# A change to a kernel

A Trainium2 kernel in raw Bass. Each change is traced through the code before it is run; then its result is given, and at the end why.

## The inputs

From the reference program:

~~~python
kernel_name = 'mk_adaln_d2_jaxref_r8_8c1278'
~~~

The reference program's inputs, by name, type and shape:

~~~text
L0_attn_x: float32 [8, 256, 128]
L0_attn_W_dkv: float32 [128, 32]
L0_attn_W_uk: float32 [32, 512]
L0_attn_W_uv: float32 [32, 512]
L0_attn_W_dq: float32 [128, 64]
L0_attn_W_uq: float32 [64, 512]
L0_attn_W_qr: float32 [64, 256]
L0_attn_W_kr: float32 [128, 32]
L0_attn_W_out: float32 [512, 128]
L0_attn_idx_wq: float32 [128, 256]
L0_attn_idx_wk: float32 [128, 64]
L0_attn_idx_w: float32 [4]
L0_attn_raw_delta: float32 [16]
L0_ffn_wqkv: float32 [2, 128, 1536]
L0_ffn_q_scale: float32 [2, 64]
L0_ffn_k_scale: float32 [2, 64]
L0_ffn_wo: float32 [2, 512, 128]
L0_ffn_ln_g: float32 [2, 128]
L0_ffn_ln_b: float32 [2, 128]
L0_ffn_w1: float32 [2, 128, 682]
L0_ffn_b1: float32 [2, 682]
L0_ffn_w2: float32 [2, 341, 128]
L0_ffn_b2: float32 [2, 128]
L0_c: float32 [8, 128]
L0_wmod: float32 [128, 768]
L1_attn_W_qkv: float32 [384, 128]
L1_attn_b_qkv: float32 [384]
L1_attn_W_out: float32 [128, 128]
L1_attn_b_out: float32 [128]
L1_ffn_gate_w: float32 [16, 128]
L1_ffn_expert_bias: float32 [16]
L1_ffn_w_gate: float32 [16, 128, 128]
L1_ffn_w_up: float32 [16, 128, 128]
L1_ffn_w_down: float32 [16, 128, 128]
L1_ffn_shared_gate_w: float32 [128, 128]
L1_ffn_shared_up_w: float32 [128, 128]
L1_ffn_shared_down_w: float32 [128, 128]
L1_c: float32 [8, 128]
L1_wmod: float32 [128, 768]
~~~

## The kernel

This version passes the check below. Parts that the changes do not touch are left out, as marked.

~~~python
import collections
import math
from contextlib import ExitStack
import numpy as np
import concourse.bass as bass
from concourse import mybir
F32 = mybir.dt.float32
BF16 = mybir.dt.bfloat16
U32 = mybir.dt.uint32
ALU = mybir.AluOpType
ACT = mybir.ActivationFunctionType
AX = mybir.AxisListType
P = 128
B, L, D = 8, 256, 128
NS = 2
ROUNDS = B // NS
NT = L // P
H, DH, DR, DC, DQ = 8, 64, 32, 32, 64
# ... lines 19 to 39 left out
PACKED_LOADS = 2
LN_AND_EXP = "natural_log_exp_and_others"
LN_SHIFT = 65536.0
def shape_constants():
# ... lines 44 to 49 left out
    ang = np.stack([turned, pos, pos]).astype(f)[:, :, None] * theta
    ang = ang.reshape(3, 2, P, DR // 2).transpose(2, 0, 1, 3).reshape(P, 6, DR // 2).astype(np.float64)
# ... lines 52 to 65 left out
    sign = np.concatenate([-np.ones(DH // 2), np.ones(DH // 2)])
# ... lines 67 to 100 left out
def slot_order():
    where = [0.0, LAG]
    left = [[(name, us) for r in range(ROUNDS) for name, us in SLOTS] for s in range(NS)]
    gathered = 0
    order = []
    while any(left):
        ready = [s for s in range(NS) if left[s]]
        can = []
        for s in ready:
            name = left[s][0][0]
            turn = gathered % NS == s
            if name == "F9" and not turn:
                continue
            can.append(s)
        s = min(can, key=lambda i: where[i])
        name, us = left[s].pop(0)
        if name == "G7":
            gathered += 1
            where[1 - s] = where[1 - s] if left[1 - s] and left[1 - s][0][0] != "F9" else max(where[1 - s], where[s])
        where[s] += us
        order.append((s, name))
    return order
# ... lines 123 to 159 left out
        self.sig, self.s, self.r, self.sent = sig, s, 0, collections.Counter()
# ... lines 161 to 176 left out
class Steps:
    def __init__(self, eng, sem):
        self.eng, self.sem, self.n = eng, sem, 0
    def mark(self, ins):
        ins.then_inc(self.sem, 1)
        self.n += 1
        return self.n
    def wait(self, n=None):
        self.eng.wait_ge(self.sem, self.n if n is None else n)
    def link(self, ins):
        self.mark(ins)
        self.wait()
ARENA = 12320
class Views:
    def __init__(self, base):
        def part(first, n, rows=P):
            return base[0:rows, first:first + n]
        def three(first, a, n, rows=P):
            return part(first, a * n, rows).rearrange("p (a n) -> p a n", a=a)
        def four(first, a, c, n, rows=P):
# ... lines 197 to 248 left out
        self.tmp = four(9632, 2, NT, D)
        self.routes = four(10144, 6, NT, E1)
        self.x_tok = three(11296, NT, D)
def program(nc, A, out, idx_scratch, score_scratch):
    ctx = ExitStack()
    with ctx:
        def sb(name, shape, dt=F32):
            return ctx.enter_context(nc.sbuf_tensor(name, shape, dt))
        sems = {}
        def sig(name):
# ... lines 259 to 275 stand in the diff
            axes = "abc"[:len(PACKED[name])]
            return view.rearrange(f"p ({' '.join(axes)}) -> p {' '.join(axes)}", **dict(zip(axes, PACKED[name])))
        ident = packed("ident")
        mask_i = packed("mask_i")
        source = packed("source")
        cT = packed("cT")
        w_kv = packed("w_kv")
# ... lines 283 to 289 stand in the diff
        ln_gb = packed("ln_gb")
        w1 = weight("w1", [P, 2, 2 * HID], late_loads)
        b1 = packed("b1")
        w2 = weight("w2", [P, 2, 3, D], late_loads)
        b2 = packed("b2")
        w1q = packed("w1q")
        w1k = packed("w1k")
        b1q = packed("b1q")
        b1k = packed("b1k")
# ... lines 299 to 301 left out
        b1v = packed("b1v")
        w1o_rows = packed("w1o_rows")
        b1o = packed("b1o")
        gate_w = packed("gate_w")
        e_bias = sb("e_bias", [P, E1])
        experts = sb("w_experts", [P, 3, E1 + 1, P])
        for i in range(3):
            late_loads.append((experts[:, i, :, :], A["experts"][:, i, :, :]))
        arena = [sb(f"arena{s}", [P, ARENA]) for s in range(NS)]
        mem = [Views(a) for a in arena]
        idxb = sb("idxb", [P, GT * RANKS], BF16)
# ... lines 313 to 322 stand in the diff
        qk_scale = qk_scale.rearrange("p (l n) -> p l n", l=2)
        rope_cos, rope_sin = (t.rearrange("p (i n) -> p i n", i=6) for t in (rope_cos, rope_sin))
# ... lines 325 to 338 stand in the diff
        center_mat = sb("center_mat", [P, P])
        eps_col = sb("eps_col", [P, 1])
        one_col = sb("one_col", [P, 1])
        shift_col = sb("shift_col", [P, 1])
        modT = sb("modT", [P, 12, B])
        ropeC = sb("ropeC", [P, 6, DR])
        ropeS = sb("ropeS", [P, 6, DR])
        rank_tab = sb("rank_tab", [GF, RANKS])
        xtab = sb("xtab", [P, 2, 2, 4 * DH])
        w_vo = sb("w_vo", [P, H, D])
        w_vo4 = sb("w_vo4", [P, 2, D])
# ... lines 350 to 358 left out
        ps = ctx.enter_context(nc.psum_tensor("ps", [P, 8, 512], F32))
# ... lines 360 to 365 left out
        def bc(ap, axis, n):
            v = ap.unsqueeze(axis)
            shape = list(v.shape)
            shape[axis] = n
            return v.broadcast_to(shape)
# ... lines 371 to 375 left out
        def sync_stream(sp, s):
# ... lines 377 to 379 left out
            for r in range(ROUNDS):
                b = NS * r + s
                of.r = r
                for name, _ in SLOTS:
                    if name == "F8":
                        sp.wait_ge(*at("top_ready", 1))
                        first = LW * RANKS
# ... lines 387 to 390 left out
                    if name == "F9":
                        last = before_in_gather(s, r)
                        if last is not None:
                            sp.wait_ge(*Signals(sig, last[0]).at("gather_mm", 12, last[1]))
                        sp.wait_ge(*at("idx_saved", 32))
                        sp.dma_start(idxb[:, :], idx_scratch[s:s + 1, :].to_broadcast([P, GT * RANKS]))\
                          .then_inc(sig(f"idx_spread{s}"), 16)
                    if name in ("G3", "G5", "G7"):
                        n = ("G3", "G5", "G7").index(name)
                        sp.wait_ge(*at("gsc_ready", n + 1))
                        to = score_scratch[s, n, :].rearrange("(m q c) -> q m c", q=4, c=512)
                        sp.dma_start(to, m.gsc[:, n, :]).then_inc(sig(f"gsc_saved{s}"), 16)
                    if name in ("G4", "G6", "A0"):
                        n = ("G4", "G6", "A0").index(name)
                        T, p0 = (0, LW) if n == 0 else (1, LW * (n - 1))
                        sp.wait_ge(*at("gsc_saved", 16 * (n + 1)))
                        if n == 0 and r > 0:
                            sp.wait_ge(*at("y_stored", 0))
                        for t in range(GP):
                            own = score_scratch[s, n, :].rearrange("(t h g u r) -> t u g h r", t=GP, h=H, g=16, u=GP)
                            sp.dma_start(m.probs_a[T][p0 + t:p0 + LW:GP, :, keys(T):], own[t, t]).then_inc(sig(f"gsc_back{T}{s}"), 16)
                    if name in ("A2", "A4"):
                        T = (0, 1)[name == "A4"]
                        sp.wait_ge(*at("u_prob", 2 * T + 2))
                        for n in ([0] if T == 0 else [1, 2]):
                            p0 = LW if n == 0 else LW * (n - 1)
                            for t in range(GP):
                                src = m.probs_a[T][p0 + t:p0 + LW:GP, :, keys(T):]
                                sp.dma_start(m.xg[:, n, RANKS * t:RANKS * t + RANKS], src).then_inc(sig(f"xg_loaded{s}"), 16)
                    if name == "E0" and r + 1 < ROUNDS:
                        sp.wait_ge(*at("x_pv", 2))
                        src = A["x"][b + NS, :, :].rearrange("(t p) d -> p t d", p=P)
                        sp.dma_start(m.x_tok, src).then_inc(sig(f"x_loaded{s}"), 16)
                    if name == "E6":
                        sp.wait_ge(*at("y_ready", 1))
                        sp.dma_start(out[b, :, :].rearrange("(t p) d -> p t d", p=P), m.y).then_inc(sig(f"y_stored{s}"), 16)
# ... lines 427 to 440 stand in the diff
            for s, name in slot_order():
                assert next(streams[s]) == name
            for s in range(NS):
                sp.wait_ge(sig(f"y_stored{s}"), 16 * ROUNDS)
        def tensor_stream(pe, s):
            m, bank = mem[s], banks(s)
# ... lines 447 to 449 left out
            def ln_center(n, src):
                mm(bank[1][:, 0:L], center_mat[:, :], src, start=True, stop=True).then_inc(*one("ln_center"))
            def ln_var(n):
                pe.wait_ge(*at("ln_squared", n + 1))
                mm(bank[2][:, 0:L], mean_mat[:, :], m.sq, start=True, stop=True).then_inc(*one("ln_var"))
            def gather(p):
# ... lines 456 to 463 left out
                for g in (2 * p, 2 * p + 1):
                    part = slice(512 * (g % 4), 512 * (g % 4) + 512)
# ... lines 466 to 600 left out
            def expert_ups(i):
                for j, e in enumerate(experts_of(i)):
                    to = bank[1] if i == 0 else bank[2 + j // 2]
# ... lines 604 to 606 left out
            def expert_downs(i):
                pe.wait_ge(*at("e_hidden", 1 if i == 0 else 2 * i + 1))
                for j, e in enumerate(experts_of(i)):
                    for k in range(NT):
                        last = mm(bank[2 + j // 2][:, 256 * (j % 2) + P * k:256 * (j % 2) + P * k + P],
                                  m.moe_h[:, L * j + P * k:L * j + P * k + P], experts[:, 2, e, :], start=True, stop=True)
                    if j % 2 or i == 0:
                        last.then_inc(*one("e_down"))
            for r in range(ROUNDS):
# ... lines 616 to 621 stand in the diff
                    last = pe.transpose(bank[0][:, cols(k)], m.x_tok[:, k, :], ident[:, :])
                last.then_inc(*one("x_turned"))
                yield "F0"
                pe.wait_ge(*at("xT_copied", 1))
# ... lines 626 to 643 left out
                mm(bank[3][0:DQ, L:], w_dq[:, :], m.hT, start=True, stop=True).then_inc(*one("a_proj"))
                yield "F1"
                pe.wait_ge(*at("a_copied", 2))
                for T in range(2):
                    n, c0 = (LW, 0) if T == 0 else (WMAX, P)
                    for i in range(2):
                        for j in range(2):
                            rows_ = slice(DH * j, DH * j + DH)
                            last = mm(bank[j][:, c0 + n * i:c0 + n * i + n], m.qi[rows_, L * (i + 1) + P * T:L * (i + 1) + P * T + P],
                                      m.qi[rows_, 0:n], start=True, stop=True)
# ... lines 654 to 659 stand in the diff
                for k in range(NT):
                    last = pe.transpose(bank[2][:, cols(k)], m.ka[:, k, :, :].rearrange("p s n -> p (s n)"), ident[:, :])
                last.then_inc(*one("ka_turned"))
# ... lines 663 to 666 left out
                mm(bank[3], m.cqT[:, cols(1)], w_q2[:, :], start=True, stop=True).then_inc(*one("q2_mm"))
# ... lines 668 to 684 left out
                for i in range(6):
# ... lines 686 to 690 left out
                    if i >= 2:
                        att_values(i - 2)
                    if 0 < i < 5:
                        u = i - 1
                        turn_probs(0, u, m.probs_a[u // 2][:, 4 * (u % 2):4 * (u % 2) + 4, :], m.tail_a[u % 2])
                    yield f"A{i}"
                pe.wait_ge(*at("xg_loaded", 192))
                for n in range(3):
                    last = pe.transpose(bank[2][:, cols(n)], m.xg[:, n, :], ident[:, :])
                last.then_inc(*one("xg_turned"))
                pe.wait_ge(*at("u_out", 4))
                for i in range(2):
                    last = mm(bank[0][:, L:], w_vo4[:, i, :], m.oTa[:, i, :], start=(i == 0), stop=(i == 1))
# ... lines 704 to 725 left out
                for l in range(2):
# ... lines 727 to 772 left out
                    for c in range(3):
                        n, c0 = HC[c], P * c
                        to = bank[0][:, L * c:L * c + L] if c < 2 else bank[1][0:n, 0:L]
# ... lines 776 to 778 left out
                    for c in range(3):
                        n, c0 = HC[c], P * c
                        to = bank[3][:, L * c:L * c + L] if c < 2 else bank[2][0:n, 0:L]
# ... lines 782 to 806 left out
                for v in range(4):
                    G, T = v // 2, v % 2
# ... lines 809 to 873 left out
                mm(bank[3][:, 3 * P:], bc(modT[:, 11, b], 1, P), ident[:, :], start=True, stop=True).then_inc(*one("route_mm"))
# ... lines 875 to 890 left out
                        expert_ups(i)
                    yield f"E{i}"
                yield "E6"
# ... lines 894 to 922 stand in the diff
            of = Signals(sig, s)
            at, one = of.at, of.one
            def copy(dst, src):
                return act.activation(dst, src, ACT.Copy)
# ... lines 927 to 929 left out
            def ln_rstd(n):
                act.wait_ge(*at("ln_var", n + 1))
                st.link(act.activation(m.rstd, bank[2][:, 0:L], ACT.Ln, bias=eps_col[:, :]))
                act.activation(m.rstd, m.rstd, ACT.Exp, scale=-0.5).then_inc(*one("ln_rstd"))
            def split_copy(i, src, n):
                if n > 0:
                    act.wait_ge(*at("kv_split", n))
                copy(m.kv_part[i], src).then_inc(*one("kv_split"))
            def query_parts(k):
# ... lines 939 to 952 left out
                copy(m.qb[:, :, 0:DC], lat).then_inc(*one("q_latent"))
            def queries_out(k):
# ... lines 955 to 957 left out
                for i in range(2):
                    src = bank[1 + i][0:GF, :].rearrange("p (h t) -> p t h", h=4)[:, p0:P, :]
                    ins = copy(m.qbT[:, t0:t1, 4 * i:4 * i + 4], src)
                ins.then_inc(*one("qb_copied"))
            def gathered_out(n):
# ... lines 963 to 965 left out
                copy(m.gathT[:, 16 * n:16 * n + 16, :], bank[3].rearrange("p (j c) -> p j c", c=DC)).then_inc(*one("gathT_ready"))
# ... lines 967 to 991 left out
            for r in range(ROUNDS):
# ... lines 993 to 1060 left out
                for t in range(GP):
                    part = slice(RANKS * t, RANKS * t + RANKS)
# ... lines 1063 to 1073 left out
                for l in range(2):
# ... lines 1075 to 1090 left out
                    for i in range(6):
# ... lines 1092 to 1096 left out
                        if i < 4:
# ... lines 1098 to 1100 left out
                            for h in range(4):
                                hh_ = 4 * half + h
                                probs = m.probs_w[i % 3][:, n * h:n * h + n]
                                ins = act.activation(probs, probs, ACT.Exp, bias=nb[s][:, i, h:h + 1],
                                                     scale=cqs[s][:, T, hh_:hh_ + 1], accum_out=ls[s][:, i, h:h + 1])
# ... lines 1106 to 1114 left out
                    for c in range(3):
# ... lines 1116 to 1118 left out
                        src = bank[0][:, L * c:L * c + L] if c < 2 else bank[1][0:n, 0:L]
# ... lines 1120 to 1135 left out
                src = bank[3][:, 0:L].rearrange("p (c e j d) -> p c e j d", c=NT, e=8, j=2)
                for j in range(2):
                    dst = m.v_own[:, :, j, :].rearrange("p c (e k d) -> p c e k d", e=8, k=2)
# ... lines 1139 to 1159 left out
                act.activation(m.rs1, m.rs1, ACT.Exp, scale=-1.0).then_inc(*one("x_rs"))
# ... lines 1161 to 1193 left out
                        act.preload_act_table_set(LN_AND_EXP)
                    yield f"E{i}"
                yield "E6"
# ... lines 1197 to 1215 stand in the diff
            of = Signals(sig, s)
            at, one = of.at, of.one
            def ln_scaled(n, dst, scale, bias):
                dve.wait_ge(*at("ln_rstd", n + 1))
                st.link(dve.tensor_tensor(dst, bank[1][:, 0:L], m.rstd, ALU.mult))
                dve.tensor_scalar(dst, dst, scale, bias, ALU.mult, ALU.add).then_inc(*one("ln_out"))
            def modulated(n, dst, c):
                ln_scaled(n, dst, modT[:, c, b:b + 1], modT[:, c - 1, b:b + 1])
# ... lines 1224 to 1226 left out
            def normed(g, u, probs, tail):
                dve.wait_ge(*at("u_exp", 4 * g + u + 1))
                st.link(dve.reciprocal(rl[s][:, u, :], ls[s][:, u, :]))
                part = probs[:, :, 0:P]
                ins = dve.tensor_tensor(part, part, bc(rl[s][:, u, :], 2, P), ALU.mult)
                if u >= 2:
                    ins = dve.tensor_tensor(tail.rearrange("p (h n) -> p h n", h=4), probs[:, :, P:WMAX],
                                            bc(rl[s][:, u, :], 2, WMAX - P), ALU.mult)
                if g == 0:
                    part = probs[:, :, keys(u // 2):]
                    ins = dve.tensor_tensor(part, part, bc(rl[s][:, u, :], 2, RANKS), ALU.mult)
# ... lines 1238 to 1243 left out
            def turned_out(g, u, dst):
                dve.wait_ge(*at("u_turned", 6 * g + (0, 0, 4, 6)[u]))
                dve.wait_ge(*at("u_pv", 4 * g + u - 1))
                dve.tensor_copy(dst[:, 512:768], bank[3][:, 256:512]).then_inc(*one("u_pt_dve"))
# ... lines 1248 to 1271 left out
            def expert_sum(g):
# ... lines 1273 to 1279 left out
                for j in range(2):
                    if j == 1:
                        st.wait()
                    for k in range(NT):
                        e = 4 * g - 4 + j
                        ins = dve.scalar_tensor_tensor(m.y[:, k, :], bank[2][:, 256 * j + P * k:256 * j + P * k + P],
# ... lines 1286 to 1289 left out
            for r in range(ROUNDS):
# ... lines 1291 to 1310 left out
                for j in range(2):
                    dve.tensor_copy(m.ka[:, :, j, 0:DC], m.kvsrc[:, :, 0:DC])
                    ins = dve.tensor_tensor(m.ka[:, :, j, DC:], m.kr_raw, m.kr_abs, ALU.add)
# ... lines 1314 to 1318 left out
                for h in range(IH):
                    for T in range(2):
                        n = LW if T == 0 else WMAX
                        first = 512 * (h % 2) + (LW * (h // 2) if T == 0 else P + WMAX * (h // 2))
                        iv = m.iscore[T][:, 0:n]
                        add = mask_i[:, (LW + RANKS) * T:(LW + RANKS) * T + n] if h == 0 else iv
                        if h > 0:
                            st.wait(done[T])
                        ins = dve.scalar_tensor_tensor(iv, m.irel[:, first:first + n], idx_w[:, h:h + 1], add, ALU.mult, ALU.add)
# ... lines 1328 to 1411 left out
                for l in range(2):
# ... lines 1413 to 1445 left out
                    for c in range(3):
# ... lines 1447 to 1450 left out
                        src = bank[3][:, L * c:L * c + L] if c < 2 else bank[2][0:n, 0:L]
                        ins = dve.scalar_tensor_tensor(m.hh[0:n, c, :], src, b1[0:n, l, 0, c:c + 1], m.gelu[0:n, c, :],
# ... lines 1453 to 1473 left out
                for v in range(4):
                    G, T = v // 2, v % 2
# ... lines 1476 to 1478 left out
                    for half in range(2):
                        src = ps[:, 4 * s + 2 * half:4 * s + 2 * half + 2, :].rearrange("p q (j n) -> p q j n", j=2)
                        to = mx1[s][:, T, 8 * G + 4 * half:8 * G + 4 * half + 4].rearrange("p (q j) -> p q j", j=2)
                        st.mark(dve.tensor_reduce(to, src, AX.X, ALU.max))
                    st.wait()
                    to = m.mneg[:, T, G, :].rearrange("p (h n) -> p h n", n=HR)[:, :, D1]
# ... lines 1485 to 1487 left out
                for G in range(2):
                    for j in range(2):
                        to = m.q_own[:, G, j, :]
                        ins = dve.scalar_tensor_tensor(to, bank[0][:, L * G:L * G + L], own_head[:, j:j + 1], to, ALU.mult, ALU.add)
# ... lines 1492 to 1512 left out
                st.wait()
                for k in range(NT):
                    st.mark(dve.match_replace(rep[:, k, :], rsm[s][:, 8 * k:8 * k + 8], sel[:, k, :], TAKEN))
                st.wait()
# ... lines 1517 to 1526 left out
                for i in range(1, 6):
                    expert_sum(i - 1)
                    if i < 5:
                        for j in range(2):
# ... lines 1531 to 1533 left out
                            part = slice(512 * j, 512 * j + 512)
                            dve.tensor_tensor(m.moe_h[:, part], m.moe_g[:, part], bank[2 + j], ALU.mult).then_inc(*one("e_hidden"))
# ... lines 1536 to 1538 left out
        def _(dve):
            st = Steps(dve, sig("dve_step"))
            dve.memset(mean_mat[:, :], 1.0 / P).then_inc(sig("cols_set"), 1)
            dve.memset(eps_col[:, :], 1e-5).then_inc(sig("cols_set"), 1)
            dve.memset(one_col[:, :], 1.0).then_inc(sig("cols_set"), 1)
# ... lines 1544 to 1608 stand in the diff
            of = Signals(sig, s)
            at, one = of.at, of.one
            def rope(k):
                q_abs, q_mu, q_c, q_s = m.q_tmp
                v8 = lambda ap: ap.rearrange("p (h n) -> p h n", h=H)
                pool.wait_ge(*at("q2_log", k + 1))
                st.link(pool.tensor_tensor(q_mu, q_mu, q_abs, ALU.add))
                if k > 0:
                    pool.wait_ge(*at("q_turned", k))
                for i, dsts in ((0, (m.qa[:, :, DC:],)), (1, (m.qb[:, :, DC:2 * DC], m.qb[:, :, 2 * DC:]))):
# ... lines 1619 to 1622 left out
                    for dst in dsts:
                        ins = pool.tensor_tensor(dst, v8(q_c), v8(q_s), ALU.add)
# ... lines 1625 to 1627 left out
            def added(l, k):
                for j in range(2):
                    own, turned = m.own[k][:, 512 * j:512 * j + 512], m.turned[k][:, 512 * j:512 * j + 512]
                    pool.wait_ge(*at("qk_parts", 4 * l + 2 * k + j + 1))
                    ins = pool.tensor_tensor(own, own, turned, ALU.add)
# ... lines 1633 to 1636 left out
            def normed_keys(l, k):
                pool.wait_ge(*at("rs_final", 2 * l + k + 1))
                own = m.own[k][:, 512:].rearrange("p (h n) -> p h n", h=H)
                pool.tensor_tensor(own, own, bc(rs[s][:, k, H:], 2, DH), ALU.mult).then_inc(*one("k_ready"))
            for r in range(ROUNDS):
# ... lines 1642 to 1645 left out
                pool.tensor_tensor(m.kv_rem[0], m.kvsrc, m.kv_part[0], ALU.subtract).then_inc(*one("kv_split"))
# ... lines 1647 to 1649 left out
                pool.tensor_tensor(m.kv_rem[1], m.kv_rem[0], m.kv_part[1], ALU.subtract).then_inc(*one("kv_split"))
                yield "F5"
                yield "F6"
                yield "F7"
                rope(1)
                yield "F8"
                yield "F9"
# ... lines 1657 to 1662 stand in the diff
                for i in range(6):
                    if i == 5:
                        pool.wait_ge(*at("gsc_saved", 48))
                        pool.memset(m.pdiag, 0.0).then_inc(*one("pdiag_zero"))
                    yield f"A{i}"
                for name in ("A6", "A7", "A8", "N1a", "N1b"):
                    yield name
                for l in range(2):
# ... lines 1671 to 1674 left out
                    st.wait()
# ... lines 1676 to 1687 left out
                st.wait()
# ... lines 1689 to 1703 left out
                for g in range(1, 5):
# ... lines 1705 to 1707 left out
                    first = m.y2 if g > 1 else m.tmp[:, 0, :, :]
                    pool.tensor_tensor(m.y2, first, m.tmp[:, 1, :, :], ALU.add).then_inc(*one("e_pool"))
# ... lines 1710 to 1714 left out
                st.link(pool.tensor_tensor(m.y, m.y, m.y2, ALU.add))
                pool.wait_ge(*at("x_res", 1))
                st.link(pool.tensor_tensor(m.y, m.y, bc(m.gate_row, 1, NT), ALU.mult))
                pool.tensor_tensor(m.y, m.y, m.x_res, ALU.add).then_inc(*one("y_ready"))
                yield "E6"
# ... lines 1720 to 1726 stand in the diff
def lay_out(a):
    f = np.float32
    n = {k: np.asarray(v) for k, v in a.items()}
    o = dict(shape_constants())
    o["x"] = n["L0_attn_x"]
    o["cT"] = np.stack([n["L0_c"].T, n["L1_c"].T], 1)
    o["wmod"] = np.stack([n["L0_wmod"], n["L1_wmod"]], 1)
    o["w_kv"] = np.concatenate([n["L0_attn_W_dkv"], n["L0_attn_W_kr"]], 1)
    o["w_ki"] = np.concatenate([n["L0_attn_idx_wk"]] * 2, 1)
    o["w_qi"] = n["L0_attn_idx_wq"]
# ... lines 1737 to 1743 stand in the diff
    o["raw_delta"] = n["L0_attn_raw_delta"].reshape(1, DR // 2)
    o["delta_col"] = np.tile(n["L0_attn_raw_delta"], GF // (DR // 2)).reshape(GF, 1)
    qs, ks = n["L0_ffn_q_scale"], n["L0_ffn_k_scale"]
    roll = lambda s: np.roll(s, DH // 2, 1)
    o["qk_scale"] = np.concatenate([qs, ks, roll(qs), roll(ks)], 1).reshape(1, 2 * 4 * DH)
    o["wqkv"] = n["L0_ffn_wqkv"].transpose(1, 0, 2)
    o["wo"] = n["L0_ffn_wo"].reshape(2, 4, P, D).transpose(2, 0, 1, 3)
# ... lines 1751 to 1761 left out
    for i, name in ((0, "q"), (1, "k")):
        rows = np.zeros((H1, HR, D), f)
        rows[:, :D1] = w[:, i]
        o["w1" + name] = rows.reshape(2, P, D).transpose(2, 0, 1)
        rows = np.zeros((H1, HR), f)
# ... lines 1767 to 1769 left out
    rows = np.zeros((H1, HR, D), f)
# ... lines 1771 to 1778 left out
    both = [np.concatenate([n[f"L1_ffn_shared_{name}_w"][None], n["L1_ffn_w_" + name]], 0)
            for name in ("gate", "up", "down")]
# ... lines 1781 to 1783 left out
def kernel(**inputs):
# ... lines 1785 to 1788 left out
    A = {k: nc.dram_tensor("in_" + k, v.shape, mybir.dt.from_np(v.dtype), kind="ExternalInput").ap()
# ... lines 1790 to 1796 left out
~~~

## The check

Each version is built for the chip and then run in the instruction-level simulator with its race detector on. The run must end, and the outputs must be finite and agree with the reference within bounds. A version can fail by a data race, a semaphore race, a deadlock, NaN or inf, wrong values, a read of memory that it has not written, or a refusal by the build. The simulator fills memory that was never written with NaN and refuses most reads of bytes that still belong to an earlier tile.

## Change 1, to the kernel above

~~~diff
--- before.py
+++ after.py
@@ -259,17 +259,17 @@
             if name not in sems:
                 sems[name] = ctx.enter_context(nc.semaphore(name))
             return sems[name]
-        loads = []
         late_loads = []
-        def weight(name, shape, to=loads):
+        def weight(name, shape, to):
             t = sb("w_" + name, shape)
             to.append((t[tuple(slice(None) for _ in shape)], A[name]))
             return t
+        packed_loads, absorb_loads, table_loads = [], [], []
         width = {name: math.prod(shape) for name, shape in PACKED.items()}
         all_packed = sb("packed", [P, sum(width.values())])
         for i in range(PACKED_LOADS):
             part = slice(*(sum(width.values()) * j // PACKED_LOADS for j in (i, i + 1)))
-            loads.append((all_packed[:, part], A["packed"][:, part]))
+            packed_loads.append((all_packed[:, part], A["packed"][:, part]))
         def packed(name):
             first = sum(width[n] for n in list(PACKED)[:list(PACKED).index(name)])
             view = all_packed[:, first:first + width[name]]
@@ -283,7 +283,7 @@
         w_ki = packed("w_ki")
         w_qi = packed("w_qi")
         w_dq = packed("w_dq")
-        w_q2 = weight("w_q2", [DQ, H * DC + H * DR])
+        w_q2 = weight("w_q2", [DQ, H * DC + H * DR], absorb_loads)
         idx_w = sb("idx_w", [P, IH])
         wqkv = weight("wqkv", [P, 2, 3 * H * DH], late_loads)
         wo = weight("wo", [P, 2, 4, D], late_loads)
@@ -313,10 +313,12 @@
         hot_ring = sb("hot_ring", [P, 2, LW * RANKS], BF16)
         gath = sb("gath", [GF, 2, LW * RANKS])
         hot = [hot_ring[:, 0, :], hot_ring[:, 1, :], idxb[:, 0:LW * RANKS], idxb[:, LW * RANKS:2 * LW * RANKS]]
-        stage = arena[1]
-        parts = np.cumsum([768, 1536, 512, 256, 256, 1024, 512, 512, 96, 96, 192, 320, 320, 32, 32, 32, 16, 128, 1, 128, 8, 16, 16, 16, 1]).tolist()
-        (wmod, uqT, ukT, uvT, w_out0, xpos, qk_scale, rope_cos, rope_sin, rope_t, mask_a, mask_w, rank_a, rank_b, rank_t,
-         delta_row, w1o, delta_col, ang, dcol, c_act, c_den, mod_tmp, b1out) = (stage[:, a:c] for a, c in zip(parts, parts[1:]))
+        def staged(first, *widths):
+            ends = np.cumsum([first, *widths]).tolist()
+            return [arena[1][:, a:c] for a, c in zip(ends, ends[1:])]
+        wmod, uqT, ukT, uvT, w_out0 = staged(768, 12 * D, 512, 256, 1024, 1024)
+        (xpos, qk_scale, rope_cos, rope_sin, rope_t, mask_a, mask_w, rank_a, rank_b, rank_t, delta_row, w1o, delta_col, ang, dcol,
+         c_act, c_den, mod_tmp, b1out) = staged(8736, 512, 512, 96, 96, 192, 320, 320, 32, 32, 32, 16, 128, 1, 128, 8, 16, 16, 64, 1)
         wmod = wmod.rearrange("p (l n) -> p l n", l=2)
         uqT, ukT, uvT, w_out0 = (t[0:DH].rearrange("p (h n) -> p h n", h=H) for t in (uqT, ukT, uvT, w_out0))
         xpos = xpos.rearrange("p (t n) -> p t n", t=2)
@@ -325,14 +327,15 @@
         rope_t = rope_t.rearrange("p (s i n) -> p s i n", s=2, i=6)
         rank_a, rank_b, rank_t, delta_col, dcol = (t[0:GF] for t in (rank_a, rank_b, rank_t, delta_col, dcol))
         ang = ang.rearrange("p (i n) -> p i n", i=8)
-        c_act, c_den, mod_tmp = (t.rearrange("p (i n) -> p i n", i=2) for t in (c_act, c_den, mod_tmp))
-        for name, t in (("xpos", xpos), ("rope_cos", rope_cos), ("rope_sin", rope_sin), ("wmod", wmod), ("uqT", uqT),
-                        ("ukT", ukT), ("uvT", uvT), ("w_out0", w_out0), ("mask_a", mask_a), ("mask_w", mask_w),
-                        ("rank_a", rank_a), ("rank_b", rank_b), ("delta_col", delta_col), ("w1o", w1o)):
-            loads.append((t, A[name]))
-        rows = [(idx_w[:, :], A["idx_w"]), (delta_row, A["raw_delta"]), (qk_scale, A["qk_scale"]), (e_bias[:, :], A["e_bias"])]
+        c_act, c_den = (t.rearrange("p (i n) -> p i n", i=2) for t in (c_act, c_den))
+        mod_tmp = mod_tmp.rearrange("p (i j b) -> p i j b", i=2, j=4)
+        for name, t in (("uqT", uqT), ("ukT", ukT), ("uvT", uvT), ("w_out0", w_out0), ("w1o", w1o)):
+            absorb_loads.append((t, A[name]))
+        for name, t in (("rope_cos", rope_cos), ("rope_sin", rope_sin), ("rank_a", rank_a), ("rank_b", rank_b), ("mask_a", mask_a),
+                        ("xpos", xpos), ("mask_w", mask_w)):
+            table_loads.append((t, A[name]))
+        table_rows = [(idx_w[:, :], A["idx_w"]), (qk_scale, A["qk_scale"]), (e_bias[:, :], A["e_bias"])]
         b1mod = sb("b1mod", [P, B])
-        ident_bf = sb("ident_bf", [P, P], BF16)
         mask_a_bf = sb("mask_a_bf", [P, P + WMAX], BF16)
         mask_w_bf = sb("mask_w_bf", [P, P + WMAX], BF16)
         mean_mat = sb("mean_mat", [P, P])
@@ -427,14 +430,21 @@
                     yield name
         @block.sync
         def _(sp):
-            for dst, src in loads:
-                sp.dma_start(dst, src).then_inc(sig("weights_loaded"), 16)
-            for dst, src in rows:
+            sp.dma_start(delta_row, A["raw_delta"].to_broadcast([P, DR // 2])).then_inc(sig("delta_loaded"), 16)
+            sp.dma_start(delta_col, A["delta_col"]).then_inc(sig("delta_loaded"), 16)
+            for dst, src in packed_loads:
+                sp.dma_start(dst, src).then_inc(sig("packed_loaded"), 16)
+            sp.dma_start(mem[0].x_tok, A["x"][0, :, :].rearrange("(t p) d -> p t d", p=P)).then_inc(sig("x_loaded0"), 16)
+            sp.dma_start(wmod, A["wmod"]).then_inc(sig("wmod_loaded"), 16)
+            for dst, src in absorb_loads:
+                sp.dma_start(dst, src).then_inc(sig("absorb_loaded"), 16)
+            sp.dma_start(mem[1].x_tok, A["x"][1, :, :].rearrange("(t p) d -> p t d", p=P)).then_inc(sig("x_loaded1"), 16)
+            for dst, src in table_rows:
                 n = dst.shape[-1] if len(dst.shape) == 2 else dst.shape[1] * dst.shape[2]
                 flat = dst if len(dst.shape) == 2 else dst.rearrange("p a n -> p (a n)")
-                sp.dma_start(flat, src.to_broadcast([P, n])).then_inc(sig("weights_loaded"), 16)
-            for s in range(NS):
-                sp.dma_start(mem[s].x_tok, A["x"][s, :, :].rearrange("(t p) d -> p t d", p=P)).then_inc(sig(f"x_loaded{s}"), 16)
+                sp.dma_start(flat, src.to_broadcast([P, n])).then_inc(sig("table_loaded"), 16)
+            for dst, src in table_loads:
+                sp.dma_start(dst, src).then_inc(sig("table_loaded"), 16)
             for dst, src in late_loads:
                 sp.dma_start(dst, src).then_inc(sig("late_loaded"), 16)
             streams = [sync_stream(sp, s) for s in range(NS)]
@@ -616,6 +626,8 @@
                 of.r = r
                 b = NS * r + s
                 pe.wait_ge(*at("x_loaded", 16))
+                if (r, s) == (0, 1):
+                    pe.wait_ge(sig("absorbed"), 2)
                 if r > 0:
                     pe.wait_ge(*at("e_silu", 0))
                 for k in range(NT):
@@ -654,6 +666,8 @@
                 last.then_inc(*one("iscore_mm"))
                 yield "F2"
                 pe.wait_ge(*at("a_copied", 3))
+                if (r, s) == (0, 0):
+                    pe.wait_ge(sig("absorbed"), 2)
                 mm(bank[3], m.cqT[:, cols(0)], w_q2[:, :], start=True, stop=True).then_inc(*one("q2_mm"))
                 yield "F3"
                 pe.wait_ge(*at("ka_ready", 1))
@@ -894,29 +908,26 @@
         @block.tensor
         def _(pe):
             mm = pe.matmul
-            pe.wait_ge(sig("weights_loaded"), 16 * (len(loads) + len(rows)))
-            for h in range(H):
-                last = mm(ps[0:DQ, 1, DC * h:DC * h + DC], uqT[:, h, :], ukT[:, h, :], start=True, stop=True)
-            last.then_inc(sig("absorb_mm"), 1)
-            for q in range(4):
+            def absorb():
+                pe.wait_ge(sig("wmod_loaded"), 16)
+                pe.wait_ge(sig("c_act_ready"), 1)
+                for j in range(12):
+                    last = mm(ps[:, 4, B * j:B * j + B], wmod[:, j // 6, D * (j % 6):D * (j % 6) + D], c_act[:, j // 6, :],
+                              start=True, stop=True)
+                last.then_inc(sig("mod_mm"), 1)
+                pe.wait_ge(sig("absorb_loaded"), 16 * len(absorb_loads))
                 for h in range(H):
-                    last = mm(ps[32 * q:32 * q + 32, 2 + h // 4, D * (h % 4):D * (h % 4) + D], uvT[:, h, :], w_out0[:, h, :],
-                              start=True, stop=True)
-            last.then_inc(sig("absorb_mm"), 1)
-            for h in range(H):
-                q = DC * (h % 4)
-                last = mm(ps[q:q + DC, 4, D * (h // 4):D * (h // 4) + D], uvT[:, h, :], w_out0[:, h, :],
-                          start=True, stop=True)
-            last.then_inc(sig("absorb_mm"), 1)
-            mm(ps[:, 5, 0:1], w1o, b1v[:, :], start=True, stop=True).then_inc(sig("absorb_mm"), 1)
-            pe.wait_ge(sig("c_act_ready"), 1)
-            for j in range(12):
-                last = mm(ps[:, 0, B * j:B * j + B], wmod[:, j // 6, D * (j % 6):D * (j % 6) + D], c_act[:, j // 6, :],
-                          start=True, stop=True)
-            last.then_inc(sig("mod_mm"), 1)
-            pe.wait_ge(sig("setup_done"), 1)
+                    mm(ps[0:DQ, 5, DC * h:DC * h + DC], uqT[:, h, :], ukT[:, h, :], start=True, stop=True)
+                for h in range(H):
+                    mm(ps[:, 6 + h // 4, D * (h % 4):D * (h % 4) + D], uvT[:, h, :], w_out0[:, h, :], start=True, stop=True)
+                mm(ps[:, 5, 256:257], w1o, b1v[:, :], start=True, stop=True).then_inc(sig("absorb_mm"), 1)
+            pe.wait_ge(sig("packed_loaded"), 16 * PACKED_LOADS)
+            pe.wait_ge(sig("centered"), 1)
             streams = [tensor_stream(pe, s) for s in range(NS)]
-            for s, name in slot_order():
+            order = slot_order()
+            for i, (s, name) in enumerate(order):
+                if i == order.index((0, "N0b")):
+                    absorb()
                 assert next(streams[s]) == name
         def scalar_stream(act, st, s):
             m, bank = mem[s], banks(s)
@@ -1197,19 +1208,26 @@
         @block.scalar
         def _(act):
             st = Steps(act, sig("act_step"))
-            act.wait_ge(sig("weights_loaded"), 16 * (len(loads) + len(rows)))
-            act.wait_ge(sig("cols_set"), 4)
-            act.activation(c_den[:, :, :], cT[:, :, :], ACT.Exp, scale=-1.0).then_inc(sig("setup_exp"), 1)
-            act.activation(ang[:, 0, :], delta_row, ACT.Exp, scale=-1.0).then_inc(sig("setup_exp"), 1)
-            act.activation(dcol[:, 0:1], delta_col, ACT.Exp, scale=-1.0).then_inc(sig("setup_exp"), 1)
+            act.wait_ge(sig("delta_loaded"), 32)
+            act.activation(ang[:, 0, :], delta_row, ACT.Exp, scale=-1.0).then_inc(sig("delta_exp"), 1)
+            act.activation(dcol[:, 0:1], delta_col, ACT.Exp, scale=-1.0).then_inc(sig("delta_exp"), 1)
+            act.wait_ge(sig("packed_loaded"), 16 * PACKED_LOADS)
+            act.activation(c_den[:, :, :], cT[:, :, :], ACT.Exp, scale=-1.0).then_inc(sig("c_exp"), 1)
             act.wait_ge(sig("delta_ready"), 2)
             for t in (ang, dcol[:, :].unsqueeze(2)):
                 for i in range(2):
                     act.activation(t[:, 5 + i, :], t[:, 3 + i, :], ACT.Sin).then_inc(sig("delta_sin"), 1)
             act.preload_act_table_set(LN_AND_EXP)
-            act.wait_ge(sig("setup_done"), 1)
+            act.wait_ge(sig("cols_set"), 4)
             streams = [scalar_stream(act, st, s) for s in range(NS)]
-            for s, name in slot_order():
+            order = slot_order()
+            for i, (s, name) in enumerate(order):
+                if i == order.index((0, "F1")):
+                    act.wait_ge(sig("absorb_mm"), 1)
+                    for j in range(4):
+                        part = slice(32 * j, 32 * j + 32)
+                        ins = act.activation(w_vo4[part, :, :], ps[part, 6:8, D * j:D * j + D], ACT.Copy)
+                    ins.then_inc(sig("absorbed"), 1)
                 assert next(streams[s]) == name
         def vector_stream(dve, st, s):
             m, bank = mem[s], banks(s)
@@ -1544,65 +1562,76 @@
             dve.memset(shift_col[:, :], 0.5 * math.log(LN_SHIFT)).then_inc(sig("cols_set"), 1)
             for s in range(NS):
                 st.mark(dve.memset(mem[s].sh, 0.0))
-            dve.wait_ge(sig("weights_loaded"), 16 * (len(loads) + len(rows)))
-            dve.wait_ge(sig("setup_exp"), 3)
-            st.link(dve.tensor_scalar(c_den[:, :, :], c_den[:, :, :], 1.0, None, ALU.add))
-            st.link(dve.reciprocal(c_act[:, :, :], c_den[:, :, :]))
-            dve.tensor_tensor(c_act[:, :, :], c_act[:, :, :], cT[:, :, :], ALU.mult).then_inc(sig("c_act_ready"), 1)
+            dve.wait_ge(sig("delta_exp"), 2)
             for t in (ang[:, 0:5, :], dcol[:, 0:5].unsqueeze(2)):
                 st.link(dve.tensor_scalar(t[:, 1, :], t[:, 0, :], 1.0, None, ALU.add))
                 st.link(dve.reciprocal(t[:, 2, :], t[:, 1, :]))
                 st.link(dve.tensor_scalar(t[:, 3, :], t[:, 2, :], -2.0 * math.pi, math.pi, ALU.mult, ALU.add))
                 dve.tensor_scalar(t[:, 4, :], t[:, 3, :], 0.5, None, ALU.mult).then_inc(sig("delta_ready"), 1)
+            dve.wait_ge(sig("packed_loaded"), 16 * PACKED_LOADS)
             dve.wait_ge(sig("cols_set"), 4)
-            st.mark(dve.tensor_tensor(center_mat[:, :], ident, mean_mat[:, :], ALU.subtract))
-            st.mark(dve.tensor_copy(ident_bf[:, :], ident[:, :]))
-            st.mark(dve.tensor_copy(mask_a_bf[:, :], mask_a))
-            st.mark(dve.tensor_copy(mask_w_bf[:, :], mask_w))
-            dve.wait_ge(sig("delta_sin"), 4)
-            for t in (ang, dcol[:, :].unsqueeze(2)):
-                st.link(dve.tensor_scalar(t[:, 5, :], t[:, 5, :], -1.0, None, ALU.mult))
-                st.link(dve.tensor_tensor(t[:, 7, :], t[:, 6, :], t[:, 6, :], ALU.mult))
-                st.link(dve.tensor_scalar(t[:, 6, :], t[:, 7, :], 2.0, -1.0, ALU.mult, ALU.add))
-            sd, cd = bc(ang[:, 5, :], 1, 6), bc(ang[:, 6, :], 1, 6)
-            hd = DR // 2
-            st.mark(dve.tensor_tensor(rope_t[:, 0, :, :], rope_cos[:, :, :], cd, ALU.mult))
-            st.link(dve.tensor_tensor(rope_t[:, 1, :, :], rope_sin[:, :, :], sd, ALU.mult))
-            st.link(dve.tensor_tensor(ropeC[:, :, 0:hd], rope_t[:, 0, :, :], rope_t[:, 1, :, :], ALU.subtract))
-            st.mark(dve.tensor_copy(ropeC[:, :, hd:DR], ropeC[:, :, 0:hd]))
-            st.mark(dve.tensor_tensor(rope_t[:, 0, :, :], rope_sin[:, :, :], cd, ALU.mult))
-            st.link(dve.tensor_tensor(rope_t[:, 1, :, :], rope_cos[:, :, :], sd, ALU.mult))
-            st.link(dve.tensor_tensor(ropeS[:, :, hd:DR], rope_t[:, 0, :, :], rope_t[:, 1, :, :], ALU.add))
-            st.mark(dve.tensor_scalar(ropeS[:, 0:4, 0:hd], ropeS[:, 0:4, hd:DR], -1.0, None, ALU.mult))
-            st.mark(dve.tensor_copy(ropeS[:, 4:6, 0:hd], ropeS[:, 4:6, hd:DR]))
-            st.link(dve.tensor_scalar(rank_t, rank_a, dcol[:, 6:7], None, ALU.mult))
-            st.link(dve.scalar_tensor_tensor(rank_tab[:, :], rank_b, dcol[:, 5:6], rank_t, ALU.mult, ALU.add))
-            st.mark(dve.memset(rank_tab[0:DC, :], 1.0))
-            for l in range(2):
-                for T in range(2):
-                    st.mark(dve.tensor_tensor(xtab[:, l, T, :], xpos[:, T, :], qk_scale[:, l, :], ALU.mult))
+            dve.tensor_tensor(center_mat[:, :], ident, mean_mat[:, :], ALU.subtract).then_inc(sig("centered"), 1)
+            dve.wait_ge(sig("c_exp"), 1)
+            st.link(dve.tensor_scalar(c_den[:, :, :], c_den[:, :, :], 1.0, None, ALU.add))
+            st.link(dve.reciprocal(c_act[:, :, :], c_den[:, :, :]))
+            dve.tensor_tensor(c_act[:, :, :], c_act[:, :, :], cT[:, :, :], ALU.mult).then_inc(sig("c_act_ready"), 1)
             dve.wait_ge(sig("mod_mm"), 1)
-            st.link(dve.tensor_copy(modT[:, :, :], ps[:, 0, 0:12 * B].rearrange("p (j b) -> p j b", b=B)))
-            for j in (1, 4, 7, 10):
-                st.mark(dve.tensor_scalar(modT[:, j, :], modT[:, j, :], 1.0, None, ALU.add))
-            for j in (2, 5, 8, 11):
-                st.mark(dve.tensor_scalar(mod_tmp[:, 0, :], modT[:, j, :], 0.0, None, ALU.is_ge))
-                st.link(dve.scalar_tensor_tensor(mod_tmp[:, 1, :], modT[:, j, :], -1.0, modT[:, j, :], ALU.mult, ALU.max))
-                st.link(dve.tensor_scalar(mod_tmp[:, 1, :], mod_tmp[:, 1, :], 0.25, None, ALU.max))
-                st.link(dve.tensor_scalar(mod_tmp[:, 0, :], mod_tmp[:, 0, :], 2.0, -1.0, ALU.mult, ALU.add))
-                st.link(dve.tensor_tensor(modT[:, j, :], mod_tmp[:, 0, :], mod_tmp[:, 1, :], ALU.mult))
-            dve.wait_ge(sig("absorb_mm"), 4)
-            st.link(dve.tensor_tensor(b1out, ps[:, 5, 0:1], b1o[:, :], ALU.add))
-            st.mark(dve.tensor_scalar(b1mod[:, :], modT[:, 8, :], b1out, None, ALU.mult))
-            st.mark(dve.tensor_copy(w_q2[:, 0:H * DC], ps[0:DQ, 1, 0:H * DC]))
-            for i in range(2):
-                st.mark(dve.tensor_copy(w_vo[:, 4 * i:4 * i + 4, :], ps[:, 2 + i, :].rearrange("p (h n) -> p h n", h=4)))
-            dve.tensor_copy(w_vo4[:, :, :], ps[:, 4, 0:2 * D].rearrange("p (i n) -> p i n", i=2))\
-               .then_inc(sig("setup_done"), 1)
-            dve.wait_ge(sig("setup_done"), 1)
-            st.wait()
+            st.link(dve.tensor_copy(modT[:, :, :], ps[:, 4, 0:12 * B].rearrange("p (j b) -> p j b", b=B)))
+            st.mark(dve.tensor_scalar(modT[:, 1::3, :], modT[:, 1::3, :], 1.0, None, ALU.add))
+            gate, sign, size = modT[:, 2::3, :], mod_tmp[:, 0], mod_tmp[:, 1]
+            st.mark(dve.tensor_scalar(sign, gate, 0.0, None, ALU.is_ge))
+            st.link(dve.scalar_tensor_tensor(size, gate, -1.0, gate, ALU.mult, ALU.max))
+            st.link(dve.tensor_scalar(size, size, 0.25, None, ALU.max))
+            st.link(dve.tensor_scalar(sign, sign, 2.0, -1.0, ALU.mult, ALU.add))
+            st.link(dve.tensor_tensor(gate, sign, size, ALU.mult))
+            def absorbed():
+                dve.wait_ge(sig("absorb_mm"), 1)
+                dve.tensor_copy(w_q2[:, 0:H * DC], ps[0:DQ, 5, 0:H * DC])
+                for i in range(2):
+                    dve.tensor_copy(w_vo[:, 4 * i:4 * i + 4, :], ps[:, 6 + i, :].rearrange("p (h n) -> p h n", h=4))
+                st.link(dve.tensor_tensor(b1out, ps[:, 5, 256:257], b1o[:, :], ALU.add))
+                dve.tensor_scalar(b1mod[:, :], modT[:, 8, :], b1out, None, ALU.mult).then_inc(sig("absorbed"), 1)
+            def rope_tables():
+                dve.wait_ge(sig("table_loaded"), 16 * (len(table_loads) + len(table_rows)))
+                dve.wait_ge(sig("delta_sin"), 4)
+                for t in (ang, dcol[:, :].unsqueeze(2)):
+                    st.link(dve.tensor_scalar(t[:, 5, :], t[:, 5, :], -1.0, None, ALU.mult))
+                    st.link(dve.tensor_tensor(t[:, 7, :], t[:, 6, :], t[:, 6, :], ALU.mult))
+                    st.link(dve.tensor_scalar(t[:, 6, :], t[:, 7, :], 2.0, -1.0, ALU.mult, ALU.add))
+                sd, cd = bc(ang[:, 5, :], 1, 6), bc(ang[:, 6, :], 1, 6)
+                hd = DR // 2
+                st.mark(dve.tensor_tensor(rope_t[:, 0, :, :], rope_cos[:, :, :], cd, ALU.mult))
+                st.link(dve.tensor_tensor(rope_t[:, 1, :, :], rope_sin[:, :, :], sd, ALU.mult))
+                st.link(dve.tensor_tensor(ropeC[:, :, 0:hd], rope_t[:, 0, :, :], rope_t[:, 1, :, :], ALU.subtract))
+                st.mark(dve.tensor_copy(ropeC[:, :, hd:DR], ropeC[:, :, 0:hd]))
+                st.mark(dve.tensor_tensor(rope_t[:, 0, :, :], rope_sin[:, :, :], cd, ALU.mult))
+                st.link(dve.tensor_tensor(rope_t[:, 1, :, :], rope_cos[:, :, :], sd, ALU.mult))
+                st.link(dve.tensor_tensor(ropeS[:, :, hd:DR], rope_t[:, 0, :, :], rope_t[:, 1, :, :], ALU.add))
+                st.mark(dve.tensor_scalar(ropeS[:, 0:4, 0:hd], ropeS[:, 0:4, hd:DR], -1.0, None, ALU.mult))
+                dve.tensor_copy(ropeS[:, 4:6, 0:hd], ropeS[:, 4:6, hd:DR]).then_inc(sig("tables_set"), 1)
+                st.wait()
+                dve.wait_ge(sig("tables_set"), 1)
+            def other_tables():
+                st.link(dve.tensor_scalar(rank_t, rank_a, dcol[:, 6:7], None, ALU.mult))
+                st.link(dve.scalar_tensor_tensor(rank_tab[:, :], rank_b, dcol[:, 5:6], rank_t, ALU.mult, ALU.add))
+                st.mark(dve.memset(rank_tab[0:DC, :], 1.0))
+                st.mark(dve.tensor_copy(mask_a_bf[:, :], mask_a))
+                st.mark(dve.tensor_copy(mask_w_bf[:, :], mask_w))
+                for l in range(2):
+                    for T in range(2):
+                        ins = dve.tensor_tensor(xtab[:, l, T, :], xpos[:, T, :], qk_scale[:, l, :], ALU.mult)
+                ins.then_inc(sig("tables_set"), 1)
+                st.wait()
+                dve.wait_ge(sig("tables_set"), 2)
             streams = [vector_stream(dve, st, s) for s in range(NS)]
-            for s, name in slot_order():
+            order = slot_order()
+            for i, (s, name) in enumerate(order):
+                if i == order.index((0, "F1")):
+                    absorbed()
+                if i == order.index((0, "F2")):
+                    rope_tables()
+                if i == order.index((0, "F8")):
+                    other_tables()
                 assert next(streams[s]) == name
         def pool_stream(pool, st, s):
             m = mem[s]
@@ -1657,6 +1686,8 @@
                 yield "F10"
                 if r > 0:
                     pool.wait_ge(*at("y_stored", 0))
+                else:
+                    pool.wait_ge(sig("tables_set"), 2)
                 pool.memset(m.probs_a[0][0:LW, :, P:], MASKED).then_inc(*one("late_masked"))
                 for i in range(8):
                     yield f"G{i}"
@@ -1720,7 +1751,7 @@
         @block.gpsimd
         def _(pool):
             st = Steps(pool, sig("pool_step"))
-            pool.wait_ge(sig("setup_done"), 1)
+            pool.wait_ge(sig("tables_set"), 1)
             streams = [pool_stream(pool, st, s) for s in range(NS)]
             for s, name in slot_order():
                 assert next(streams[s]) == name
@@ -1737,7 +1768,7 @@
     o["w_dq"] = n["L0_attn_W_dq"]
     o["uqT"] = n["L0_attn_W_uq"].reshape(DQ, H, DH).transpose(2, 1, 0)
     o["ukT"] = n["L0_attn_W_uk"].reshape(DC, H, DH).transpose(2, 1, 0)
-    o["uvT"] = n["L0_attn_W_uv"].reshape(DC, H, DH).transpose(2, 1, 0)
+    o["uvT"] = np.tile(n["L0_attn_W_uv"].reshape(DC, H, DH).transpose(2, 1, 0), (1, 1, 4))
     o["w_out0"] = n["L0_attn_W_out"].reshape(H, DH, D).transpose(1, 0, 2)
     o["w_q2"] = np.concatenate([n["L0_attn_W_qr"], n["L0_attn_W_qr"]], 1)
     o["idx_w"] = n["L0_attn_idx_w"].reshape(1, IH)
~~~

### Trace

**Step 1. Hunks in order.**
- Lists: `loads` and `rows` become `packed_loads`, `absorb_loads`, `table_loads` and `table_rows`. `weight` loses its default `to`, and `w_q2` goes to `absorb_loads`.
- Staging: two areas of `arena[1]`, starting at columns 768 and 8736. `uvT` widens to 1024 columns, `mod_tmp` to 64. `ident_bf` is removed.
- Sync: loads are reordered under `delta_loaded`, `packed_loaded`, `wmod_loaded`, `absorb_loaded` and `table_loaded`.
- Tensor: stream 1 waits `absorbed` 2 at its start, stream 0 at F2. Set-up matmuls move into `absorb()`, banks 4 to 7, before (0, "N0b").
- Scalar: split set-up Exp operations; `w_vo4` is written before (0, "F1").
- Vector: set-up splits into early work, `absorbed()`, `rope_tables()` and `other_tables()`.
- Pool: waits `tables_set` 1 at the start, and 2 before the first `probs_a` memset.
- Host: `uvT` is tiled four times.

**Step 2. Staging ranges.** From 768: `wmod` ends at 2304, `uqT` 2816, `ukT` 3072, `uvT` 4096, `w_out0` 5120. From 8736: `xpos` 9248, `qk_scale` 9760, the two rope inputs 9952, `rope_t` 10144, the masks 10784, the rank areas 10880, `delta_row` 10896, `w1o` 11024, `delta_col` 11025, `ang` 11153, `dcol` 11161, `c_act` 11177, `c_den` 11193, `mod_tmp` 11257, `b1out` 11258. `x_tok` begins at 11296, so the early load of `mem[1].x_tok` touches none of it. The widths give 19 pieces for 19 names, and 5 for 5.

Where `mem[1].sh` lies is left out, so its memset against the DMA loads cannot be checked.

**Step 3. Shapes of the absorbed product.** Tiling `[64, 8, 32]` by `(1, 1, 4)` gives `[64, 8, 128]`, and the view of 1024 columns with `h=8` agrees. For h = 0 the matmul writes `ps[:, 6, 0:128]`, for h = 5 `ps[:, 7, 128:256]`, for h = 7 `ps[:, 7, 384:512]`. Each output sits in one bank.

The old `w_vo4` held head h at partitions 32·(h%4), plane h//4. The new copy takes `ps[part, 6:8, D * j:D * j + D]`: plane i, group j, head 4i + j. The copy of W_uv on partitions 32j onwards is the same tile. Values agree. Bank 5 holds columns 0 to 255 and column 256. Each `start=True` clears bits, not data, and nothing accumulates there.

**Step 4. Can set-up lock?** Vector does early delta work, then `c_act_ready`, then `dve.wait_ge(sig("mod_mm"), 1)` before its streams. PE emits `mod_mm` only just before (0, "N0b"), after F0 and N0a of stream 0. F0 needs `x_loaded`, `packed_loaded` and `centered`; the last precedes the `mod_mm` wait. After F0, PE meets `pe.wait_ge(*at("xT_copied", 1))`. If Vector made that signal, there would be a cycle. The producer is in left-out lines; Scalar, which has `copy`, can enter its streams after `delta_ready` and `cols_set`, neither of which needs `mod_mm`. This remains unproved but has a plain reading without a cycle.

**Step 5. `absorbed`.** PE waits 2 at (0, F2) and at stream 1's start. Scalar adds one and Vector one, both before their (0, F1), and both need `absorb_mm` 1, issued before PE's N0b. Value 2 needs both, so one increment cannot stand for the other. If (1, F0) came before (0, N0b) in `slot_order`, PE would block itself; that depends on `LAG` and `SLOTS`, which are left out.

**Step 6. PSUM ownership.** Stream 0 uses banks 0 to 3; absorb uses 4 to 7. Vector's `modT` copy of bank 4 is linked before `absorbed()`. Stream 1's first transpose follows `absorbed` 2, so no stream 1 write meets the set-up reads.

Do the readers conflict among themselves? Vector reads `ps[:, 6 + i, :]` while Scalar reads `ps[part, 6:8, ...]`, and both wait only on `absorb_mm`. Nothing orders them. The Trainium skill (PSUM — Partial Sum Buffer) says two engines on one bank and quadrant at once collide, reads against reads included. Vector first copies bank 5, but Scalar's four copies last long enough to overlap. On the chip this is a real hazard. Both are reads, so the bytes do not depend on their order; whether the simulator models the port collision is not shown.

**Step 7. Vector completion and data.** `w_q2` and `w_vo` copies carry no mark; the closing `absorbed` increment is on the later `b1mod` instruction. The Trainium skill (VectorE: DVE Perf Modes) says the next operation does not start until the pipe empties, but that this is not a data-visibility fence. Here, between the copies and `b1mod`, `st.link` on `b1out` makes Vector wait for a completion of a later instruction on the strict FIFO. PE then waits on the increment after it, which closes this.

`w_q2`'s DMA belongs to `absorb_loaded`, awaited by PE before `absorb_mm`, so the overwrite of its first 256 columns follows the load. `b1v` and `cT` are covered by `packed_loaded`.

**Step 8. Modulation.** `modT[:, 1::3, :]` picks 1, 4, 7, 10; `2::3` picks 2, 5, 8, 11. Each is `[P, 4, 8]`, matching `mod_tmp[:, i]`. The link on `size` also waits for the marked `sign` and the scale addition, since `Steps.n` counts all. The later links preserve the old arithmetic: magnitude at least 0.25, sign 2x − 1.

**Step 9. Delta and tables.** `delta_loaded` needs 32, both DMAs in full. Exp gives `delta_exp` 2, Vector gives `delta_ready` 2, Scalar writes columns 5 and 6 and gives `delta_sin` 4. `rope_tables` waits that and 16·(7 + 3) = 160. `idx_w` and `e_bias` are among those rows. `tables_set` goes to 1, and Pool's first wait meets only that. Then `rank_tab`, the masks and `xtab` finish, and it becomes 2. Vector waits for its own marks and for `tables_set` 1 and then 2, so later readers on Vector are ordered.

**Step 10. Tables still staged while stream 1 runs.** Before (0, F8), stream 1 may already be running. Pool's write to `probs_a[0]` gets `pool.wait_ge(sig("tables_set"), 2)`. Printed late buffers `tmp` at 9632 and `routes` at 10144 belong to the expert slots, far later. Other fields of lines 197 to 248 are left out, so overlap with earlier writers cannot be settled. Uses of `mask_a_bf` and any remaining use of `ident_bf` are left out too.

**Step 11. Weighing.** Printed values, counts and waits agree. The riskiest new access is the paired read of banks 6 and 7: `act.activation(w_vo4[part, :, :], ...)` against Vector's `w_vo` copy. No line orders the two; what keeps the result intact in a byte-level race check is that both only read, after `absorb_mm`. If bank collisions are checked, it would fail as B. Second come the unseen slot order (D) and arena overlap. With no printed write left unordered, the forecast leans to a pass, with clear doubt.

Verdict before the run: it passes the check (chance of passing: 57 in 100).

### Result

The version failed with a data race.

~~~text
PsumBankConflict: PSUM bank conflict (core 0): DVE READ(ps) and the earlier Activation READ(ps) both use PSUM bank 6, partitions 0-31, and nothing orders them: the earlier instruction is Activation instruction #12 and engine DVE is only synchronized with Activation instructions through #11.
Prior Instruction I-7862 : ACT Activation wait:S[absorb_mm]>=1 out=[dt.float32@w_vo4_set:[[256, 32], [1, 256]]] in=[dt.float32@ps_set+3072:[[4096, 32], [512, 2], [1, 128]], 0, 1, 0] func=ActivationFunctionType.Copy 
Current Instruction I-11013 : DVE TensorCopy out=[dt.float32@w_vo_set:[[1024, 128], [1, 512]]] in=[dt.float32@ps_set+3072:[[4096, 128], [1, 512]]] 
~~~

## Trying a fix

Step 6 found this. Activation instruction #12, I-7862, and the DVE `TensorCopy` I-11013 both read from offset 3072, or 6 · 512, bank 6. DVE is synchronized only through #11. Vector must await Scalar's first `absorbed` increment before its `w_vo` copies, covering banks 6 and 7.

~~~diff
--- before.py
+++ after.py
@@ -1588,4 +1588,5 @@
                 dve.wait_ge(sig("absorb_mm"), 1)
                 dve.tensor_copy(w_q2[:, 0:H * DC], ps[0:DQ, 5, 0:H * DC])
+                dve.wait_ge(sig("absorbed"), 1)
                 for i in range(2):
                     dve.tensor_copy(w_vo[:, 4 * i:4 * i + 4, :], ps[:, 6 + i, :].rearrange("p (h n) -> p h n", h=4))
~~~

Scalar's only `absorbed` increment sits on its fourth copy, and Vector's own comes after the new wait, so value 1 can only mean Scalar's reads are done. The total stays 2 for PE. The new risk is a cycle if Scalar, before (0, "F1"), needs something Vector makes from that slot on; both streams follow one slot order, so that is unlikely. A hidden arena overlap among left-out fields remains the larger doubt. Chance of passing: 71 in 100.

The patched version passed the check.

The run confirms that ordering Vector's `w_vo` copies after Scalar's reads cures the conflict; the patched version was not run on a chip. "Vector must await" in the cause is too strong: the reverse order would also separate the reads. The patch gives up any overlap of Vector's `w_vo` copies with Scalar's copies and also holds back `b1out` and `b1mod`, which read no bank that Scalar reads. That no cycle arises was a guess about left-out slots; the run ended without one.

## Why change 1 failed

The rule that decides the case is in the message: two engines use one PSUM bank and quadrant and nothing orders them, even when both only read; the Trainium skill's PSUM page says that two engines on one bank and quadrant at once collide, reads against reads included. The page measures colliding reads returning wrong data with error status 1004, so a chip can be harmed. Whether these two overlap in time was not run, but nothing prevents it.

Before the change Vector alone copied `w_vo` and `w_vo4`, from separate banks, after `absorb_mm` 4.

The trace in hindsight. Step 6 found the exact pair and the rule, then let it go: "Both are reads, so the bytes do not depend on their order; whether the simulator models the port collision is not shown." On the chip the first half contradicts the page it had just cited. The second half was true of the printed check, which names no bank conflict, but it gave no ground to lean to a pass. Step 11 repeats the slip with "no printed write left unordered", treating a read pair as harmless. Step 6's remark that Scalar's copies "last long enough to overlap" was not needed: the check asks for ordering, and both waits are `absorb_mm` 1.

Step 7's closing of the unmarked copies through the `b1out` link stands in the patched version. The possible deadlock of steps 4 and 5 did not occur: the patched version keeps the `mod_mm` wait and both of PE's waits for `absorbed` 2. The arena doubt likewise showed no fault in the simulator. Steps 1 and 5 put stream 0's wait on PE at F2; it stands after `yield "F2"`, so it runs in the slot that ends at `yield "F3"`, a misplacement without effect on the outcome.

To carry over. When two engines access PSUM, for example in copies split between Vector and Scalar behind one shared wait, list each access's bank and 32-partition quadrant and require an order between the engines on any overlap, even when both only read.
